# Attention probabilities: transposition moved from TensorE through PSUM to fp16 DMA transposes, with the softmax split steps rescheduled

A Trainium2 kernel in raw Bass, reviewed for correctness before it was run.

## The reference

~~~python
import numpy as np
import jax
import jax.numpy as jnp
def _softmax(x, axis=-1):
    return jax.nn.softmax(x, axis=axis)
def _gelu(x):
    return jax.nn.gelu(x, approximate=True)
def _silu(x):
    return jax.nn.silu(x)
def _sigmoid(x):
    return jax.nn.sigmoid(x)
def _layernorm(x, axis=-1, eps=1e-05):
    m = jnp.mean(x, axis=axis, keepdims=True)
    v = jnp.var(x, axis=axis, keepdims=True)
    return (x - m) / jnp.sqrt(v + eps)
def _scatter_add(tgt, idx, src, axis=0):
    return tgt.at[idx].add(src)
def _segment_sum(src, seg, n):
    return jax.ops.segment_sum(src, seg, n)
kernel_name = 'mk_cond_resid_d2_seqx_r8_5a005d'
def setup_inputs(seed: int=0):
    np.random.seed(seed)
    _w = jnp.asarray
    def _rec_inputs():
        import jax
        import jax.numpy as jnp
        _rk = jax.random.key(seed)
        x = -1.394e-06 + 0.9999 * jax.random.normal(jax.random.fold_in(_rk, 1), (16, 128, 256), jnp.float32)
        _lenS = 128 - jax.random.randint(jax.random.fold_in(_rk, 7), (16,), 0, max(1, 128 // 4) + 1, jnp.int32)
        _lenS2 = 128 - jax.random.randint(jax.random.fold_in(_rk, 8), (16,), 0, max(1, 128 // 4) + 1, jnp.int32)
        cond_2048 = -0.00499425 + 1.0058 * jax.random.normal(jax.random.fold_in(_rk, 11), (16, 256), jnp.float32)
        return (x, cond_2048)
    x, cond_2048 = _rec_inputs()
    def _L0_cond_setup():
        import jax, jax.numpy as jnp
        import numpy as np
        B, T, D = (16, 128, 256)
        key = jax.random.key(seed)
        k0, k1, k2, k3 = jax.random.split(key, 4)
        scale = 1.0 / np.sqrt(D)
        return {'initial_state': jax.random.normal(k0, (B, D), jnp.float32), 'inputs': jax.random.normal(k1, (B, T, D), jnp.float32), 'W_ih': jax.random.normal(k2, (D, 3 * D), jnp.float32) * scale, 'W_hh': jax.random.normal(k3, (D, 3 * D), jnp.float32) * scale, 'b_ih': jnp.zeros((3 * D,), jnp.float32), 'b_hh': jnp.zeros((3 * D,), jnp.float32)}
    _L0_cond_all = _L0_cond_setup()
    _L0_cond_in = {k: v for k, v in _L0_cond_all.items() if k in ('W_ih', 'W_hh', 'b_ih', 'b_hh')}
    del _L0_cond_all
    def _L1_cond_setup():
        import jax, jax.numpy as jnp
        import numpy as np
        DIM = 256
        H = 16
        DH = 128
        INNER = H * DH
        MLP = 4 * DIM
        B, T = (2, 256)
        EPS = 1e-06
        def _ln(x):
            mu = jnp.mean(x, axis=-1, keepdims=True)
            var = jnp.var(x, axis=-1, keepdims=True)
            return (x - mu) * jax.lax.rsqrt(var + EPS)
        key = jax.random.key(seed)
        ks = jax.random.split(key, 12)
        s = 0.02
        return {'x': jax.random.normal(ks[0], (B, T, DIM), jnp.float32), 'timestep_embed': jax.random.normal(ks[1], (B, DIM), jnp.float32), 'ada_w': jax.random.normal(ks[2], (DIM, 6 * DIM), jnp.float32) * s, 'ada_b': jnp.zeros((6 * DIM,), jnp.float32), 'qkv_w': jax.random.normal(ks[3], (DIM, 3 * INNER), jnp.float32) * s, 'qkv_b': jnp.zeros((3 * INNER,), jnp.float32), 'out_w': jax.random.normal(ks[4], (INNER, DIM), jnp.float32) * s, 'out_b': jnp.zeros((DIM,), jnp.float32), 'ffn_w1': jax.random.normal(ks[5], (DIM, MLP), jnp.float32) * s, 'ffn_b1': jnp.zeros((MLP,), jnp.float32), 'ffn_w2': jax.random.normal(ks[6], (MLP, DIM), jnp.float32) * s, 'ffn_b2': jnp.zeros((DIM,), jnp.float32)}
    _L1_cond_all = _L1_cond_setup()
    _L1_cond_in = {k: v for k, v in _L1_cond_all.items() if k in ('ada_w', 'ada_b', 'qkv_w', 'qkv_b', 'out_w', 'out_b', 'ffn_w1', 'ffn_b1', 'ffn_w2', 'ffn_b2')}
    del _L1_cond_all
    return {'x': x, 'cond_2048': cond_2048, 'L0_cond_W_ih': _L0_cond_in['W_ih'], 'L0_cond_W_hh': _L0_cond_in['W_hh'], 'L0_cond_b_ih': _L0_cond_in['b_ih'], 'L0_cond_b_hh': _L0_cond_in['b_hh'], 'L1_cond_ada_w': _L1_cond_in['ada_w'], 'L1_cond_ada_b': _L1_cond_in['ada_b'], 'L1_cond_qkv_w': _L1_cond_in['qkv_w'], 'L1_cond_qkv_b': _L1_cond_in['qkv_b'], 'L1_cond_out_w': _L1_cond_in['out_w'], 'L1_cond_out_b': _L1_cond_in['out_b'], 'L1_cond_ffn_w1': _L1_cond_in['ffn_w1'], 'L1_cond_ffn_b1': _L1_cond_in['ffn_b1'], 'L1_cond_ffn_w2': _L1_cond_in['ffn_w2'], 'L1_cond_ffn_b2': _L1_cond_in['ffn_b2']}
def reference(x, cond_2048, L0_cond_W_ih, L0_cond_W_hh, L0_cond_b_ih, L0_cond_b_hh, L1_cond_ada_w, L1_cond_ada_b, L1_cond_qkv_w, L1_cond_qkv_b, L1_cond_out_w, L1_cond_out_b, L1_cond_ffn_w1, L1_cond_ffn_b1, L1_cond_ffn_w2, L1_cond_ffn_b2):
    import jax
    import jax.numpy as jnp
    def _L0_cond_ref(initial_state, inputs, W_ih, W_hh, b_ih, b_hh):
        import jax, jax.numpy as jnp
        import numpy as np
        B, T, D = (16, 128, 256)
        def cell(h, x):
            gi = x @ W_ih + b_ih
            gh = h @ W_hh + b_hh
            i_r, i_z, i_n = jnp.split(gi, 3, axis=-1)
            h_r, h_z, h_n = jnp.split(gh, 3, axis=-1)
            r = jax.nn.sigmoid(i_r + h_r)
            z = jax.nn.sigmoid(i_z + h_z)
            n = jnp.tanh(i_n + r * h_n)
            h_new = (1.0 - z) * n + z * h
            return (h_new, h_new)
        xs = jnp.swapaxes(inputs, 0, 1)
        _, hs = jax.lax.scan(cell, initial_state, xs)
        return jnp.swapaxes(hs, 0, 1)
    def _L1_cond_ref(x, timestep_embed, ada_w, ada_b, qkv_w, qkv_b, out_w, out_b, ffn_w1, ffn_b1, ffn_w2, ffn_b2):
        import jax, jax.numpy as jnp
        import numpy as np
        DIM = 256
        H = 16
        DH = 128
        INNER = H * DH
        MLP = 4 * DIM
        B, T = (2, 256)
        EPS = 1e-06
        def _ln(x):
            mu = jnp.mean(x, axis=-1, keepdims=True)
            var = jnp.var(x, axis=-1, keepdims=True)
            return (x - mu) * jax.lax.rsqrt(var + EPS)
        Bc, Tc, D = x.shape
        ada = (timestep_embed @ ada_w + ada_b)[:, None, :]
        shift1, scale1, gate1, shift2, scale2, gate2 = jnp.split(ada, 6, axis=-1)
        x1 = _ln(x) * (1.0 + scale1) + shift1
        qkv = (x1 @ qkv_w + qkv_b).reshape(Bc, Tc, 3, H, DH)
        q, k, v = (qkv[:, :, 0], qkv[:, :, 1], qkv[:, :, 2])
        scale = DH ** (-0.5)
        attn = jnp.einsum('bthd,bshd->bhts', q, k) * scale
        attn = jax.nn.softmax(attn, axis=-1)
        attn_out = jnp.einsum('bhts,bshd->bthd', attn, v).reshape(Bc, Tc, INNER)
        attn_out = attn_out @ out_w + out_b
        x = x + gate1 * attn_out
        x2 = _ln(x) * (1.0 + scale2) + shift2
        h = jax.nn.gelu(x2 @ ffn_w1 + ffn_b1, approximate=False)
        x = x + gate2 * (h @ ffn_w2 + ffn_b2)
        return x
    x = x + _L0_cond_ref(cond_2048, x, L0_cond_W_ih, L0_cond_W_hh, L0_cond_b_ih, L0_cond_b_hh)
    x = x + _L1_cond_ref(x, cond_2048, L1_cond_ada_w, L1_cond_ada_b, L1_cond_qkv_w, L1_cond_qkv_b, L1_cond_out_w, L1_cond_out_b, L1_cond_ffn_w1, L1_cond_ffn_b1, L1_cond_ffn_w2, L1_cond_ffn_b2)
    return x
_drawn_inputs = setup_inputs
def setup_inputs(seed=0):
    import zlib
    import numpy as np
    out = dict(_drawn_inputs(seed))
    spreads = {'L0_cond_b_ih': (0.0, 0.1),
     'L0_cond_b_hh': (0.0, 0.1),
     'L1_cond_ada_b': (0.0, 0.684),
     'L1_cond_qkv_b': (0.0, 0.519),
     'L1_cond_out_b': (0.0, 0.538),
     'L1_cond_ffn_b1': (0.0, 0.8),
     'L1_cond_ffn_b2': (0.0, 0.493)}
    factors = {'L1_cond_qkv_w': 3.415, 'L1_cond_ffn_w1': 3.03, 'L1_cond_ffn_w2': 2.818}
    for name, (base, spread) in spreads.items():
        noise = np.random.default_rng([zlib.crc32(name.encode()), seed]).standard_normal(out[name].shape)
        drawn = base * np.exp(spread * noise) if base else spread * noise
        out[name] = jnp.asarray(drawn.astype(out[name].dtype))
    for name, factor in factors.items():
        out[name] = (out[name] * factor).astype(out[name].dtype)
    return out
~~~

## The kernel before

This version passed the check below.

Parts that the change does not touch are left out, as marked.

~~~python
import concourse.bass as bass
from concourse import mybir
from contextlib import ExitStack
import math
P = 128
B, T, D = 16, 128, 256
KD = D // P
GATES = 3 * D
GM = GATES // P
H, DH = 16, 128
INNER = H * DH
MLP = 4 * D
FM = MLP // P
ADA = 6 * D // P
QUAD = 4
NG = B // QUAD
N = QUAD * T
BS = 8
NBL = T // BS
GB = KD * B
assert BS * B == P
EPS = 1e-6
SCALE = DH ** -0.5
WCOLS = (3 * INNER * KD + H * D + KD * MLP + FM * D)
PB = 4
PC = WCOLS // (NBL * PB)
assert PC * PB * NBL == WCOLS
GK = 32 + 2 * GM
HEADS = NG * H
LAG = 3
TILES = NG * FM
HALF = N // 2
ROWS_AT, BACK_AT = 13, 17
FORWARD, BACK = {5: 0, 6: 1}, {9: 0, 10: 1}
HIGH = {13: 0, 14: 1}
BI, BH, BA, BQ = 0, GM, 2 * GM, 2 * GM + ADA
BV = BQ + 2 * H
BO = BQ + 3 * H
B1 = BO + KD
B2 = B1 + FM
NB = B2 + KD
SH1, SC1, G1, SH2, SC2, G2 = (i * KD for i in range(6))
def build(nc, x, cols_in, gate_rows, W_ih, W_hh, ada_a, ada_r, ada_b, weights, out):
    f32, f16 = mybir.dt.float32, mybir.dt.float16
    ALU, ACT, AX = mybir.AluOpType, mybir.ActivationFunctionType, mybir.AxisListType
    ctx = ExitStack()
    with ctx:
        def sb(name, shape, dt=f32, scope=ctx):
            return scope.enter_context(nc.sbuf_tensor(name, shape, dt))
        def sem(name):
            return ctx.enter_context(nc.semaphore(name))
# ... lines 52 to 106 left out
        rstd = sb("rstd", [P, QUAD])
        veps = sb("veps", [P, QUAD])
        tin = sb("tin", [P, QUAD, KD, T])
        nat0 = sb("nat0", [P, QUAD, D])
        xn = sb("xn", [P, QUAD, D])
        yf = sb("yf", [P, QUAD, KD, T])
        qT_hi = sb("qT_hi", [P, N], f16)
        qT_lo = sb("qT_lo", [P, N], f16)
        kT_hi = sb("kT_hi", [P, N], f16)
        kT_lo = sb("kT_lo", [P, N], f16)
        v_hi = sb("v_hi", [P, 2, N], f16)
        v_lo = sb("v_lo", [P, 2, N], f16)
        pT_hi = sb("pT_hi", [P, N], f16)
        pT_lo = sb("pT_lo", [P, N], f16)
        aT_hi = sb("aT_hi", [P, 2, N], f16)
        aT_lo = sb("aT_lo", [P, 2, N], f16)
        prob = sb("prob", [P, QUAD, T])
        pn = sb("pn", [P, 2, QUAD, T])
        mx = sb("mx", [P, QUAD])
        nmx = sb("nmx", [P, QUAD])
        den = sb("den", [P, QUAD])
        rden = sb("rden", [P, QUAD])
        gated = sb("gated", [P, KD, QUAD, T])
        hf = sb("hf", [P, 2, N])
        hid_hi = sb("hid_hi", [P, 2, N], f16)
        hid_lo = sb("hid_lo", [P, 2, N], f16)
        yT = sb("yT", [P, NG, QUAD, KD, T])
        bank = [ctx.enter_context(nc.psum_tensor(f"bank{i}", [P, 512], f32)) for i in range(8)]
        bT = small[:, 0:NB]
        cond_row = small[:, NB:NB + GB]
        condT = cond_row.rearrange("p (k b) -> p k b", k=KD)
        condR = small[:, NB + GB:NB + GB + GB * BS].rearrange("p (k r) -> p k r", k=KD)
        AT_O = KD * 3 * INNER
# ... lines 140 to 144 left out
        w2_hi, w2_lo = (w[:, AT_2:WCOLS].rearrange("p (m c) -> p m c", m=FM) for w in (w_hi, w_lo))
        def sems(names):
            return [sem(n) for n in names.split()]
        stage_in = sems("stage_in0 stage_in1")
# ... lines 149 to 151 left out
        (grow_in, small_in, adaw_in, rest_in, ident0, ident_ok, const_ok, zero_ok, table_ok, state_ok,
         wih_h, wih_l, whh_h, whh_l, gpair0, ghi_ok, gpair_ok, sel_ok, selrz_ok, pick_ok, rows_mm, rows_ok,
         ada_mm, ada_add, ada_ok, piece_hi, piece_lo) = sems(
             "grow_in small_in adaw_in rest_in ident0 ident_ok const_ok zero_ok table_ok state_ok "
             "wih_h wih_l whh_h whh_l gpair0 ghi_ok gpair_ok sel_ok selrz_ok pick_ok rows_mm rows_ok "
             "ada_mm ada_add ada_ok piece_hi piece_lo")
        (r_mm, hn_mm, z_mm, r_ok, z_ok, n_ok, npre_ok, u_ok, hhi_ok, h32_ok, hlo_ok) = sems(
            "r_mm hn_mm z_mm r_ok z_ok n_ok npre_ok u_ok hhi_ok h32_ok hlo_ok")
        xt_hi, xt_lo = sems("xt_hi xt_lo")
        xr_ok, lb_T, lb_st, lb_ag, lb_ve, lb_r, lb_a, lb_b, lb_B, lb_hi, lb_lo = sems(
            "xr_ok lb_T lb_st lb_ag lb_ve lb_r lb_a lb_b lb_B lb_hi lb_lo")
        (ln_in, ln_ag, ln_p, ln_nat, ln_T, ln_st, ln_ve, ln_rstd, ln_xn, ln_B, ln_y, ln_hi, ln_lo) = sems(
            "ln_in ln_ag ln_p ln_nat ln_T ln_st ln_ve ln_rstd ln_xn ln_B ln_y ln_hi ln_lo")
        (q_mm, k_mm, v_mm, s_mm, p_T, a_mm, o_mm, q_h, k_h, v_h, q_l, k_l, v_l, s_mx, s_nm, s_exp, s_rd, s_pn,
         p_h, p_l, a_h, a_l, o_gated, o_res) = sems(
             "q_mm k_mm v_mm s_mm p_T a_mm o_mm q_h k_h v_h q_l k_l v_l s_mx s_nm s_exp s_rd s_pn "
             "p_h p_l a_h a_l o_gated o_res")
        (f_up, f_gelu, f_hi, f_lo, f_down, rest_a, rest_ok, f_out) = sems(
            "f_up f_gelu f_hi f_lo f_down rest_a rest_ok f_out")
        y_out = sem("y_out")
        block = ctx.enter_context(nc.Block())
        halves = (slice(0, GATES // 2), slice(GATES // 2, GATES))
        r_bank, z_bank, n_bank = (bank[0], bank[3]), (bank[1], bank[6]), (bank[2], bank[7])
        r_cols, z_cols = ([ps[:, 0:BS * GB].rearrange("p (t j) -> p t j", t=BS) for ps in pair]
                          for pair in (r_bank, z_bank))
        n_cols = [ps[:, :].rearrange("p (t j s) -> p t j s", t=BS, s=2) for ps in n_bank]
        row_ps, back_ps = bank[5][:, 0:D], bank[5][:, D:2 * D].rearrange("p (k c) -> p k c", k=KD)
        xr_v = xr[:, :, :, :].rearrange("p k n (b t) -> p k b n t", b=B)
        def by_block(ap):
            return ap.rearrange("p j (n t) -> p j n t", t=BS)
        @block.sync
        def _(sp):
            def load_x(n):
                sp.dma_start(x32[:, n % 4, :, :], x[n, :, :, :]).then_inc(x_in[n % 4], 16)
            def load_pieces(r):
                sp.dma_start(stage[:, r % 2, :], weights[:, r * PB * PC:(r + 1) * PB * PC]).then_inc(stage_in[r % 2], 16)
            sp.dma_start(grow[:, :], gate_rows).then_inc(grow_in, 16)
            sp.dma_start(small[:, :], cols_in).then_inc(small_in, 16)
            for n in range(3):
                load_x(n)
            load_pieces(0)
            sp.dma_start(adaw[:, :, :], ada_a).then_inc(adaw_in, 16)
            sp.dma_start(adab[:, :], ada_b[0:2 * D].unsqueeze(0).broadcast_to([P, 2 * D])).then_inc(adaw_in, 16)
            for r in range(NBL - 1):
                if r > 0:
                    sp.wait_ge(piece_lo, r * PB)
                load_pieces(r + 1)
                if r + 3 < NBL:
                    if r > 0:
                        sp.wait_ge(xr_ok, 2 * r)
                    load_x(r + 3)
                if r == 2:
                    sp.dma_start(adar[:, :, :], ada_r).then_inc(rest_in, 16)
            for g in range(NG - 1):
                sp.wait_ge(f_out, g * QUAD + QUAD)
                sp.dma_start(out[:, g, :, :, :], yT[:, g, :, :, :]).then_inc(y_out, 16)
            for j in range(QUAD):
                sp.wait_ge(f_out, (NG - 1) * QUAD + j + 1)
                sp.dma_start(out[:, NG - 1, j, :, :], yT[:, NG - 1, j, :, :]).then_inc(y_out, 16)
            sp.wait_ge(y_out, 16 * (NG - 1 + QUAD))
        @block.gpsimd
        def _(pool):
            nc.gpsimd.memset(ident[:, :], 0.0).then_inc(ident0, 1)
            pool.wait_ge(ident0, 1)
            nc.gpsimd.affine_select(out=ident[:, :], in_=ident[:, :], compare_op=ALU.not_equal, fill=1.0, base=0,
                                    pattern=[[-1, P]], channel_multiplier=1).then_inc(ident_ok, 1)
            pool.wait_ge(ident_ok, 1)
            nc.gpsimd.tensor_copy(ident16[:, :], ident[:, :]).then_inc(const_ok, 1)
            nc.gpsimd.memset(nhalf[:, :], -0.5).then_inc(const_ok, 1)
            add, sub, gtt = ALU.add, ALU.subtract, nc.gpsimd.tensor_tensor
            gtt(sel[:, :], ident[0:GK, 0:2 * GM], ident[0:GK, 32:32 + 2 * GM], add).then_inc(sel_ok, 1)
            pool.wait_ge(sel_ok, 1)
            gtt(selrz[:, :], sel[:, 0:4], sel[:, GM:GM + 4], add).then_inc(selrz_ok, 1)
# ... lines 225 to 229 left out
            nc.gpsimd.tensor_copy(pick[:, 0:2 * GB].rearrange("p (m b) -> p m b", b=B),
                                  selrz[:, :].unsqueeze(2).broadcast_to([GK, 4, B])).then_inc(pick_ok, 1)
            def piece_low(j, t1):
                pool.wait_ge(piece_hi, j + 1)
# ... lines 234 to 255 left out
            def norm_in(g):
                pool.wait_ge(o_res, g + 1)
                if g > 0:
                    pool.wait_ge(ln_T, g)
# ... lines 260 to 269 left out
            def sum_rest(g):
                quad = slice(g * QUAD, (g + 1) * QUAD)
                pool.wait_ge(o_res, g + 1)
                for k in range(KD):
                    gtt(xr_v[:, k, quad, :, :], xr_v[:, k, quad, :, :],
                        by_block(gb2[:, k, quad].unsqueeze(2).broadcast_to([P, QUAD, T])), add).then_inc(rest_a, 1)
                pool.wait_ge(rest_a, g * KD + KD)
                for k in range(KD):
# ... lines 278 to 289 left out
        def _(pe):
            def product(ps, w, a, start, stop):
                mm = nc.tensor.matmul
                mm(ps, w[0], a[0], start=start, stop=False, skip_group_check=True)
# ... lines 294 to 424 left out
            def norm_pair(g, back, pair):
# ... lines 426 to 429 left out
                for i in range(2 * KD):
                    j, k = 2 * pair + i // KD, i % KD
                    src = xn[:, j, k * P:(k + 1) * P] if back else tin[:, j, k, :]
                    mm = nc.tensor.transpose(bank[4][:, i * P:(i + 1) * P], src, ident[:, :])
                mm.then_inc(ln_B if back and pair else ln_T if pair else ln_p, 1)
            def project_out(d):
                g, head = d // H, d % H
                pe.wait_ge(a_l, d + 1)
                if g > 0 and head == 0:
                    pe.wait_ge(o_gated, g)
                for k in range(KD):
                    w = slice(head * D + k * P, head * D + (k + 1) * P)
                    mm = product(bank[6 + k][:, :], (wo_hi[:, w], wo_lo[:, w]), (aT_hi[:, d % 2, :], aT_lo[:, d % 2, :]),
                                 head == 0, head == H - 1)
                if head == H - 1:
                    mm.then_inc(o_mm, 1)
            def turn(d):
                pe.wait_ge(s_pn, d + 1)
                for j in range(QUAD):
                    mm = nc.tensor.transpose(bank[4][:, j * T:(j + 1) * T], pn[:, d % 2, j, :], ident[:, :])
                mm.then_inc(p_T, 1)
            def tall(d, which, free, ready):
                g, head = d // H, d % H
                if d == 0:
                    mm = first_head(which, last, False)
                else:
                    pe.wait_ge(free, d)
                    w = slice((which * H + head) * DH, (which * H + head + 1) * DH)
                    for k in range(KD):
                        mm = product(bank[which][:, :], (wq_hi[:, k, w], wq_lo[:, k, w]),
                                     (y_hi[:, k, g * QUAD:(g + 1) * QUAD, :], y_lo[:, k, g * QUAD:(g + 1) * QUAD, :]),
                                     k == 0, k == KD - 1)
                mm.then_inc(ready, 1)
# ... lines 463 to 466 left out
            def values(d):
                g, head = d // H, d % H
                if d > 0:
                    pe.wait_ge(v_l, d)
                w = slice((2 * H + head) * DH, (2 * H + head + 1) * DH)
                for j in range(QUAD):
                    for k in range(KD):
                        mm = product(bank[2][:, j * DH:(j + 1) * DH],
                                     (y_hi[:, k, g * QUAD + j, :], y_lo[:, k, g * QUAD + j, :]),
                                     (wq_hi[:, k, w], wq_lo[:, k, w]), j == 0 and k == 0, k == KD - 1)
                mm.then_inc(v_mm, 1)
            def scores(d):
                pe.wait_ge(q_l, d + 1)
                pe.wait_ge(k_l, d + 1)
                if d > 0:
                    pe.wait_ge(s_exp, d)
                for j in range(QUAD):
                    c = slice(j * T, (j + 1) * T)
                    mm = product(bank[3][:, c], (qT_hi[:, c], qT_lo[:, c]), (kT_hi[:, c], kT_lo[:, c]),
                                 j == 0, True)
                mm.then_inc(s_mm, 1)
            def attend(d):
                pe.wait_ge(p_l, d + 1)
                for j in range(QUAD):
                    c = slice(j * T, (j + 1) * T)
                    mm = product(bank[5][:, c], (v_hi[:, d % 2, c], v_lo[:, d % 2, c]), (pT_hi[:, c], pT_lo[:, c]),
                                 j == 0, True)
                mm.then_inc(a_mm, 1)
            def up(t):
                g, m = t // FM, t % FM
                quad = slice(g * QUAD, (g + 1) * QUAD)
                if m == 0:
                    pe.wait_ge(ln_lo, g + 1)
                if t > 1:
                    pe.wait_ge(f_gelu, t - 1)
                w = slice(m * P, (m + 1) * P)
                for k in range(KD):
                    mm = product(bank[m % 2][:, :], (w1_hi[:, k, w], w1_lo[:, k, w]),
                                 (y_hi[:, k, quad, :], y_lo[:, k, quad, :]), k == 0, k == KD - 1)
                mm.then_inc(f_up, 1)
# ... lines 507 to 526 left out
                    pe.wait_ge(f_lo, TILES + half)
                    for k in range(KD):
                        mm = down_half(FM - 1, k, half)
                    mm.then_inc(f_down, 1)
            for d in range(HEADS):
                g, i = d // H, d % H
                if d == 1:
                    pe.wait_ge(piece_lo, NBL * PB)
                if g > 0 and i - 1 in FORWARD:
                    pe.wait_ge(ln_nat, 4 * (g - 1) + FORWARD[i - 1] + 1)
                if g > 0 and i - 1 in BACK:
                    pe.wait_ge(ln_nat, 4 * (g - 1) + BACK[i - 1] + 3)
                if d > 1:
                    turn(d - 2)
                if d == 0 or d > 2:
                    queries(d)
                if d >= LAG and not (g > 0 and i == LAG):
                    project_out(d - LAG)
                keys(d)
                if d > 1:
                    attend(d - 2)
                if g > 0 and i in FORWARD:
                    norm_pair(g - 1, False, FORWARD[i])
                if g > 0 and i in BACK:
                    norm_pair(g - 1, True, BACK[i])
                values(d)
                if d < 2:
                    queries(d + 1)
                scores(d)
                if g > 0 and i == LAG:
                    project_out(d - LAG)
            turn(HEADS - 2)
            up(0)
            project_out(HEADS - 3)
            attend(HEADS - 2)
            turn(HEADS - 1)
            up(1)
            project_out(HEADS - 2)
            attend(HEADS - 1)
            down(0)
            up(2)
            project_out(HEADS - 1)
            down(1)
            for t in range(3, TILES):
                up(t)
                down(t - 1)
                if t == ROWS_AT:
                    pe.wait_ge(o_gated, NG)
                    norm_rows(NG - 1)
                elif t == BACK_AT:
# ... lines 577 to 579 left out
        def _(act):
            copy, ident_f = ACT.Copy, ACT.Identity
            for full, w, landed in ((wih32, W_ih, wih_in), (whh32, W_hh, whh_in)):
                for k in range(KD):
                    act.dma_start(full[:, k, :], w[:, k, :]).then_inc(landed[k], 16)
            def x_high(n):
                act.wait_ge(x_in[n % 4], (n // 4 + 1) * 16)
                nc.scalar.activation(xb_hi[:, n % 2, :, :], x32[:, n % 4, :, :], copy).then_inc(xt_hi, 1)
            def y_high(n):
                act.wait_ge(lb_B, n + 1)
                nc.scalar.activation(y_hi[:, :, :, n * BS:(n + 1) * BS],
                                     back_ps.rearrange("p k (b t) -> p k b t", b=B), copy).then_inc(lb_hi, 1)
            def piece_high(j):
                r, i = j // PB, j % PB
                if i == 0:
                    act.wait_ge(stage_in[r % 2], (r // 2 + 1) * 16)
                nc.scalar.activation(w_hi[:, j * PC:(j + 1) * PC], stage[:, r % 2, i * PC:(i + 1) * PC], copy
                                     ).then_inc(piece_hi, 1)
            act.wait_ge(zero_ok, 1)
            nc.scalar.activation(zg[:, :], zr[:, :, 0], ACT.Sigmoid).then_inc(table_ok, 1)
            def gate_high(hi, full, landed, done, k):
                act.wait_ge(landed[k], 16)
                for c in halves:
                    nc.scalar.activation(hi[:, k, c], full[:, k, c], copy).then_inc(done, 1)
            gate_high(wih_hi, wih32, wih_in, wih_h, 0)
            x_high(0)
# ... lines 606 to 608 left out
            for r in range(NBL):
                for s in range(BS):
                    t1 = r * BS + (s + 1)
                    act.wait_ge(r_mm, t1)
                    nc.scalar.activation(zr[:, :, 1], r_cols[r % 2][:, s, :], ACT.Sigmoid).then_inc(r_ok, 1)
                    act.wait_ge(z_mm, t1)
                    nc.scalar.activation(zg[:, :], z_cols[r % 2][:, s, :], ACT.Sigmoid).then_inc(z_ok, 1)
                    nc.scalar.activation(zz[:, :, 1], z_cols[r % 2][:, s, :], ACT.Sigmoid, scale=-1.0)
                    act.wait_ge(npre_ok, t1)
                    nc.scalar.activation(nu[:, :, 0], npre[:, :, 1], ACT.Tanh).then_inc(n_ok, 1)
                    if r == 0 and s == 0:
# ... lines 620 to 627 left out
            def norm_high(g, half):
                act.wait_ge(ln_y, g + 1)
                two = slice(2 * half, 2 * half + 2)
                b = slice(g * QUAD + 2 * half, g * QUAD + 2 * half + 2)
                nc.scalar.activation(y_hi[:, :, b, :].rearrange("p k j t -> p j k t"), yf[:, two, :, :], copy
                                     ).then_inc(ln_hi, 1)
            def gate_out(g, k, seqs=range(QUAD)):
                act.wait_ge(o_mm, g + 1)
                for j in seqs:
                    b = g * QUAD + j
                    op = nc.scalar.activation(gated[:, k, j, :], bank[6 + k][:, j * T:(j + 1) * T], ident_f,
                                              bias=gbo[:, k, b:b + 1], scale=ada[:, G1 + k, b:b + 1])
                if k == KD - 1 and seqs[-1] == QUAD - 1:
                    op.then_inc(o_gated, 1)
            def norm_copy(g, back, pair):
                if pair == 0:
                    act.wait_ge(ln_p, 2 * g + back + 1)
                elif back:
                    act.wait_ge(ln_B, g + 1)
                else:
                    act.wait_ge(ln_T, g + 1)
                nc.scalar.activation(nat0[:, 2 * pair:2 * pair + 2, :], bank[4][:, :].rearrange("p (j d) -> p j d", j=2),
                                     copy).then_inc(ln_nat, 1)
            def prob_high(d):
                act.wait_ge(p_T, d + 1)
                nc.scalar.activation(pT_hi[:, :], bank[4][:, :], copy).then_inc(p_h, 1)
            def softmax(d):
                act.wait_ge(s_nm, d + 1)
                if d > 0:
                    act.wait_ge(s_pn, d)
                for j in range(QUAD):
                    op = nc.scalar.activation(prob[:, j, :], bank[3][:, j * T:(j + 1) * T], ACT.Exp,
                                              bias=nmx[:, j:j + 1], scale=SCALE, accum_out=den[:, j:j + 1])
                op.then_inc(s_exp, 1)
            def query_high(d):
                act.wait_ge(q_mm, d + 1)
                if d > 0:
                    act.wait_ge(s_mm, d)
                nc.scalar.activation(qT_hi[:, :], bank[0][:, :], ident_f,
                                     bias=bT[:, BQ + d % H:BQ + d % H + 1]).then_inc(q_h, 1)
            def key_high(d):
                act.wait_ge(k_mm, d + 1)
                nc.scalar.activation(kT_hi[:, :], bank[1][:, :], ident_f,
                                     bias=bT[:, BQ + H + d % H:BQ + H + d % H + 1]).then_inc(k_h, 1)
            def value_high(d):
                act.wait_ge(v_mm, d + 1)
                nc.scalar.activation(v_hi[:, d % 2, :], bank[2][:, :], copy).then_inc(v_h, 1)
            def attend_high(d):
                act.wait_ge(a_mm, d + 1)
                nc.scalar.activation(aT_hi[:, d % 2, :], bank[5][:, :], ident_f,
                                     bias=bT[:, BV + d % H:BV + d % H + 1]).then_inc(a_h, 1)
            def feed_forward(t, parts=(slice(0, N),)):
                a = t % 2
                act.wait_ge(f_up, t + 1)
                if t > 1:
                    act.wait_ge(f_lo, t - 1)
                    act.wait_ge(f_down, t - 1)
                for i, c in enumerate(parts):
                    nc.scalar.activation(hf[:, a, c], bank[a][:, c], ACT.Gelu,
                                         bias=bT[:, B1 + t % FM:B1 + t % FM + 1]).then_inc(f_gelu, 1)
                    act.wait_ge(f_gelu, t + i + 1)
                    nc.scalar.activation(hid_hi[:, a, c], hf[:, a, c], copy).then_inc(f_hi, 1)
            for d in range(HEADS):
                g, i = d // H, d % H
                if d > 1:
                    prob_high(d - 2)
                if d > 0:
                    softmax(d - 1)
                query_high(d)
                key_high(d)
                if g > 0 and i == LAG - 1:
                    gate_out(g - 1, 0)
                if d > 1:
                    attend_high(d - 2)
                if g > 0 and i in FORWARD:
                    norm_copy(g - 1, False, FORWARD[i])
                if g > 0 and i in BACK:
                    norm_copy(g - 1, True, BACK[i])
                if g > 0 and i in HIGH:
                    norm_high(g - 1, HIGH[i])
                value_high(d)
                if g > 0 and i == LAG - 1:
                    gate_out(g - 1, 1)
            prob_high(HEADS - 2)
            softmax(HEADS - 1)
            feed_forward(0)
            attend_high(HEADS - 2)
            prob_high(HEADS - 1)
            feed_forward(1)
            attend_high(HEADS - 1)
            for t in range(2, TILES - 1):
                feed_forward(t)
                if 4 <= t < 8:
                    gate_out(NG - 1, (t - 4) // 2, range(2 * (t % 2), 2 * (t % 2) + 2))
                elif t in (BACK_AT + 3, BACK_AT + 4):
                    norm_high(NG - 1, t - BACK_AT - 3)
            feed_forward(TILES - 1, (slice(0, HALF), slice(HALF, N)))
        @block.vector
        def _(dve):
            tt, ts, stt = nc.vector.tensor_tensor, nc.vector.tensor_scalar, nc.vector.scalar_tensor_tensor
            copy = nc.vector.tensor_copy
            nc.vector.memset(zz[:, :, :], 0.0)
            nc.vector.memset(zr[:, :, :], 0.0).then_inc(zero_ok, 1)
            nc.vector.memset(gpair[:, :], 0.0).then_inc(gpair0, 1)
            def spread(src, n):
                return src.unsqueeze(2).broadcast_to([P, n, B])
            dve.wait_ge(grow_in, 16)
            copy(ghi[:, :], grow[:, :]).then_inc(ghi_ok, 1)
            dve.wait_ge(gpair0, 1)
            copy(gpair[0:2 * GM, :], grow[0:2 * GM, :])
            dve.wait_ge(ghi_ok, 1)
            tt(gpair[32:GK, :], grow[32:GK, :], ghi[32:GK, :], ALU.subtract).then_inc(gpair_ok, 1)
            dve.wait_ge(small_in, 16)
            copy(hs[:, 1, BS - 1, :, 1], cond_row).then_inc(state_ok, 1)
            copy(h_hi[:, :, 1], cond_row).then_inc(hhi_ok, 1)
            dve.wait_ge(state_ok, 1)
            dve.wait_ge(hhi_ok, 1)
            tt(h_lo[:, :], cond_row, h_hi[:, :, 1], ALU.subtract).then_inc(hlo_ok, 1)
            def gate_low(lo, full, hi, high, done, k):
                for i, c in enumerate(halves):
                    dve.wait_ge(high, 2 * k + i + 1)
                    tt(lo[:, k, c], full[:, k, c], hi[:, k, c], ALU.subtract).then_inc(done, 1)
            def x_low(n):
                dve.wait_ge(xt_hi, n + 1)
                tt(xb_lo[:, n % 2, :, :], x32[:, n % 4, :, :], xb_hi[:, n % 2, :, :], ALU.subtract).then_inc(xt_lo, 1)
            gate_low(wih_lo, wih32, wih_hi, wih_h, wih_l, 0)
            x_low(0)
# ... lines 755 to 770 left out
            def rows_scale(n):
                dve.wait_ge(lb_ag, n + 1)
                dve.wait_ge(rows_ok, 2)
                stt(ra[:, :], row_ps, mvb[:, 0:1], scale_rows[:, :], ALU.subtract, ALU.mult).then_inc(lb_a, 1)
            def rows_shift(n):
                dve.wait_ge(lb_a, n + 1)
                dve.wait_ge(lb_r, n + 1)
                stt(rb[:, :], ra[:, :], rsb[:, :], shift_rows[:, :], ALU.mult, ALU.add).then_inc(lb_b, 1)
            def y_low(n):
                dve.wait_ge(lb_hi, n + 1)
                at = slice(n * BS, (n + 1) * BS)
                tt(y_lo[:, :, :, at], back_ps.rearrange("p k (b t) -> p k b t", b=B), y_hi[:, :, :, at],
                   ALU.subtract).then_inc(lb_lo, 1)
            def row_modulation(half):
                dve.wait_ge(rows_mm, half + 1)
                if half == 0:
                    tt(shift_rows[:, :], bank[5][:, 0:D], adab[:, 0:D], ALU.add).then_inc(rows_ok, 1)
                else:
                    stt(scale_rows[:, :], bank[5][:, D:2 * D], 1.0, adab[:, D:2 * D], ALU.add, ALU.add
                        ).then_inc(rows_ok, 1)
            def modulation_sums():
                dve.wait_ge(ada_mm, 1)
                tt(ada[:, G1:ADA, :], bank[4][:, G1 * B:ADA * B].rearrange("p (m b) -> p m b", b=B),
                   bT[:, BA + G1:BA + ADA].unsqueeze(2).broadcast_to([P, ADA - G1, B]), ALU.add).then_inc(ada_add, 1)
            def modulation_gates():
                dve.wait_ge(ada_add, 1)
# ... lines 797 to 801 left out
            for r in range(NBL):
                for s in range(BS):
# ... lines 804 to 811 left out
                    before = hs[:, 1 - r % 2, BS - 1, :, 1] if s == 0 else hs[:, r % 2, s - 1, :, 1]
                    tt(nu[:, :, 1], zg[:, :], before, ALU.mult).then_inc(u_ok, 1)
                    dve.wait_ge(u_ok, t1)
                    dve.wait_ge(n_ok, t1)
# ... lines 816 to 821 left out
                    dve.wait_ge(h32_ok, t1)
                    tt(h_lo[:, :], hs[:, r % 2, s, :, 1], h_hi[:, :, 1], ALU.subtract).then_inc(hlo_ok, 1)
                    if r > 0 and s in row_work:
                        row_work[s](r - 1)
# ... lines 826 to 850 left out
            def norm_var(g):
                dve.wait_ge(ln_st, g * QUAD + QUAD)
                even_mean, even_m2, odd_mean, odd_m2 = (st6[:, :, i] for i in (1, 2, 4, 5))
                tt(part[:, 0, :], even_mean, odd_mean, ALU.add).then_inc(ln_ag, 1)
                tt(part[:, 1, :], even_mean, odd_mean, ALU.subtract).then_inc(ln_ag, 1)
                tt(part[:, 2, :], even_m2, odd_m2, ALU.add).then_inc(ln_ag, 1)
                dve.wait_ge(ln_ag, g * 6 + 3)
                ts(mean[:, :], part[:, 0, :], 0.5, None, ALU.mult).then_inc(ln_ag, 1)
                stt(msq[:, :], part[:, 1, :], 0.25, part[:, 1, :], ALU.mult, ALU.mult).then_inc(ln_ag, 1)
                ts(mvar[:, :], part[:, 2, :], 1.0 / D, EPS, ALU.mult, ALU.add).then_inc(ln_ag, 1)
                dve.wait_ge(ln_ag, g * 6 + 6)
                tt(veps[:, :], msq[:, :], mvar[:, :], ALU.add).then_inc(ln_ve, 1)
            def norm_scale(g):
                dve.wait_ge(ln_rstd, g + 1)
# ... lines 865 to 881 left out
                    op.then_inc(ln_y, 1)
            def score_max(d):
                dve.wait_ge(s_mm, d + 1)
                nc.vector.reduce_max(mx[:, :], bank[3][:, :].rearrange("p (j s) -> p j s", j=QUAD),
                                     AX.X).then_inc(s_mx, 1)
                dve.wait_ge(s_mx, d + 1)
                nc.vector.tensor_scalar_mul(nmx[:, :], mx[:, :], -SCALE).then_inc(s_nm, 1)
            def value_low(d):
                dve.wait_ge(v_h, d + 1)
                tt(v_lo[:, d % 2, :], bank[2][:, :], v_hi[:, d % 2, :], ALU.subtract).then_inc(v_l, 1)
            def prob_low(d):
                dve.wait_ge(p_h, d + 1)
                tt(pT_lo[:, :], bank[4][:, :], pT_hi[:, :], ALU.subtract).then_inc(p_l, 1)
            def softmax(d):
                dve.wait_ge(s_exp, d + 1)
                nc.vector.reciprocal(rden[:, :], den[:, :]).then_inc(s_rd, 1)
                dve.wait_ge(s_rd, d + 1)
                tt(pn[:, d % 2, :, :], prob[:, :, :], rden[:, :].unsqueeze(2).broadcast_to([P, QUAD, T]),
                   ALU.mult).then_inc(s_pn, 1)
            def query_low(d):
                dve.wait_ge(q_h, d + 1)
                stt(qT_lo[:, :], bank[0][:, :], bT[:, BQ + d % H:BQ + d % H + 1], qT_hi[:, :], ALU.add,
                    ALU.subtract).then_inc(q_l, 1)
            def key_low(d):
                dve.wait_ge(k_h, d + 1)
                stt(kT_lo[:, :], bank[1][:, :], bT[:, BQ + H + d % H:BQ + H + d % H + 1], kT_hi[:, :], ALU.add,
                    ALU.subtract).then_inc(k_l, 1)
            def attend_low(d):
                dve.wait_ge(a_h, d + 1)
                stt(aT_lo[:, d % 2, :], bank[5][:, :], bT[:, BV + d % H:BV + d % H + 1], aT_hi[:, d % 2, :], ALU.add,
                    ALU.subtract).then_inc(a_l, 1)
            def residual(g):
                quad = slice(g * QUAD, (g + 1) * QUAD)
                dve.wait_ge(o_gated, g + 1)
                for k in range(KD):
                    op = tt(by_block(xr2[:, k, quad, :]), by_block(gated[:, k, :, :]), xr_v[:, k, quad, :, :], ALU.add)
                op.then_inc(o_res, 1)
            def feed_forward(t, parts=(slice(0, N),)):
                for i, c in enumerate(parts):
                    dve.wait_ge(f_hi, t + i + 1)
                    tt(hid_lo[:, t % 2, c], hf[:, t % 2, c], hid_hi[:, t % 2, c], ALU.subtract).then_inc(f_lo, 1)
            def sum_group(g, seqs):
                dve.wait_ge(f_down, (g + 1) * FM + (seqs[0] // 2 if g == NG - 1 else 0))
# ... lines 925 to 929 left out
                            total = bank[2 + g % 2 * 2 + k][:, j * T:(j + 1) * T]
                        else:
                            total = bank[4 + j // 2 * 2 + k][:, j % 2 * T:(j % 2 + 1) * T]
                        op = stt(yT[:, g, j, k, :].rearrange("p (n t) -> p n t", t=BS),
                                 total.rearrange("p (n t) -> p n t", t=BS),
                                 ada[:, G2 + k, b:b + 1], xr_v[:, k, b, :, :], ALU.mult, ALU.add)
                    op.then_inc(f_out, 1)
            for d in range(HEADS):
                g, i = d // H, d % H
                if d > 0:
                    score_max(d - 1)
                    value_low(d - 1)
                if d > 1:
                    prob_low(d - 2)
                if d > 0:
                    softmax(d - 1)
                query_low(d)
                key_low(d)
                if d > 1:
                    attend_low(d - 2)
                if g > 0 and i == LAG:
                    residual(g - 1)
                elif g > 0 and i == 7:
                    norm_stats(g - 1)
                    norm_var(g - 1)
                elif g > 0 and i == 8:
                    norm_scale(g - 1)
                elif g > 0 and i in (11, 12):
                    norm_modulate(g - 1, range(2 * (i - 11), 2 * (i - 11) + 2))
            score_max(HEADS - 1)
            value_low(HEADS - 1)
            prob_low(HEADS - 2)
            softmax(HEADS - 1)
            feed_forward(0)
            attend_low(HEADS - 2)
            prob_low(HEADS - 1)
            feed_forward(1)
            attend_low(HEADS - 1)
            for t in range(2, TILES - 1):
                feed_forward(t)
                if t >= FM and t % FM < 2:
                    sum_group(t // FM - 1, range(2 * (t % FM), 2 * (t % FM) + 2))
                elif t == FM + 2:
                    residual(NG - 1)
                elif t == ROWS_AT:
                    norm_stats(NG - 1)
                elif t == ROWS_AT + 1:
                    norm_var(NG - 1)
# ... lines 978 to 984 left out
def kernel(**inputs):
# ... lines 986 to 1015 left out
    for name, value in host.items():
        v = _np.ascontiguousarray(value)
        arrays[f"in_{name}"] = v
        args.append(nc.dram_tensor(f"in_{name}", v.shape, mybir.dt.from_np(v.dtype), kind="ExternalInput").ap())
    args.append(nc.dram_tensor("out", (P, NG, QUAD, KD, T), mybir.dt.float32, kind="ExternalOutput").ap())
# ... lines 1021 to 1025 left out
~~~

## The change

The change frees TensorE and PSUM bank 4 from transposing each head's softmax probabilities. ScalarE and VectorE now split the normalised row-major `pn` into fp16 halves `p_hi` and `p_lo`, and the SP queue transposes each half straight into `pT_hi` and `pT_lo` with `dma_start_transpose`. The splits run one head earlier than before, so the DMA latency is hidden behind the next head's query, key and value work. `attend` then waits for both transposes on the new semaphore `p_turn`.

~~~diff
--- before.py
+++ after.py
@@ -115,14 +115,16 @@
         kT_hi = sb("kT_hi", [P, N], f16)
         kT_lo = sb("kT_lo", [P, N], f16)
         v_hi = sb("v_hi", [P, 2, N], f16)
         v_lo = sb("v_lo", [P, 2, N], f16)
-        pT_hi = sb("pT_hi", [P, N], f16)
-        pT_lo = sb("pT_lo", [P, N], f16)
+        pT_hi = sb("pT_hi", [P, QUAD, T], f16)
+        pT_lo = sb("pT_lo", [P, QUAD, T], f16)
         aT_hi = sb("aT_hi", [P, 2, N], f16)
         aT_lo = sb("aT_lo", [P, 2, N], f16)
         prob = sb("prob", [P, QUAD, T])
-        pn = sb("pn", [P, 2, QUAD, T])
+        pn = sb("pn", [P, N])
+        p_hi = sb("p_hi", [P, N], f16)
+        p_lo = sb("p_lo", [P, N], f16)
         mx = sb("mx", [P, QUAD])
         nmx = sb("nmx", [P, QUAD])
         den = sb("den", [P, QUAD])
         rden = sb("rden", [P, QUAD])
@@ -161,12 +163,12 @@
         xr_ok, lb_T, lb_st, lb_ag, lb_ve, lb_r, lb_a, lb_b, lb_B, lb_hi, lb_lo = sems(
             "xr_ok lb_T lb_st lb_ag lb_ve lb_r lb_a lb_b lb_B lb_hi lb_lo")
         (ln_in, ln_ag, ln_p, ln_nat, ln_T, ln_st, ln_ve, ln_rstd, ln_xn, ln_B, ln_y, ln_hi, ln_lo) = sems(
             "ln_in ln_ag ln_p ln_nat ln_T ln_st ln_ve ln_rstd ln_xn ln_B ln_y ln_hi ln_lo")
-        (q_mm, k_mm, v_mm, s_mm, p_T, a_mm, o_mm, q_h, k_h, v_h, q_l, k_l, v_l, s_mx, s_nm, s_exp, s_rd, s_pn,
-         p_h, p_l, a_h, a_l, o_gated, o_res) = sems(
-             "q_mm k_mm v_mm s_mm p_T a_mm o_mm q_h k_h v_h q_l k_l v_l s_mx s_nm s_exp s_rd s_pn "
-             "p_h p_l a_h a_l o_gated o_res")
+        (q_mm, k_mm, v_mm, s_mm, a_mm, o_mm, q_h, k_h, v_h, q_l, k_l, v_l, s_mx, s_nm, s_exp, s_rd, s_pn,
+         p_h, p_l, p_turn, a_h, a_l, o_gated, o_res) = sems(
+             "q_mm k_mm v_mm s_mm a_mm o_mm q_h k_h v_h q_l k_l v_l s_mx s_nm s_exp s_rd s_pn "
+             "p_h p_l p_turn a_h a_l o_gated o_res")
         (f_up, f_gelu, f_hi, f_lo, f_down, rest_a, rest_ok, f_out) = sems(
             "f_up f_gelu f_hi f_lo f_down rest_a rest_ok f_out")
         y_out = sem("y_out")
         block = ctx.enter_context(nc.Block())
@@ -201,8 +203,16 @@
                         sp.wait_ge(xr_ok, 2 * r)
                     load_x(r + 3)
                 if r == 2:
                     sp.dma_start(adar[:, :, :], ada_r).then_inc(rest_in, 16)
+            def turn(d):
+                for half_ok, src, dst in ((p_h, p_hi, pT_hi), (p_l, p_lo, pT_lo)):
+                    sp.wait_ge(half_ok, d + 1)
+                    if d > 0:
+                        sp.wait_ge(a_mm, d)
+                    sp.dma_start_transpose(dst[:, :, :], src[:, :]).then_inc(p_turn, 16)
+            for d in range(HEADS):
+                turn(d)
             for g in range(NG - 1):
                 sp.wait_ge(f_out, g * QUAD + QUAD)
                 sp.dma_start(out[:, g, :, :, :], yT[:, g, :, :, :]).then_inc(y_out, 16)
             for j in range(QUAD):
@@ -442,13 +452,8 @@
                     mm = product(bank[6 + k][:, :], (wo_hi[:, w], wo_lo[:, w]), (aT_hi[:, d % 2, :], aT_lo[:, d % 2, :]),
                                  head == 0, head == H - 1)
                 if head == H - 1:
                     mm.then_inc(o_mm, 1)
-            def turn(d):
-                pe.wait_ge(s_pn, d + 1)
-                for j in range(QUAD):
-                    mm = nc.tensor.transpose(bank[4][:, j * T:(j + 1) * T], pn[:, d % 2, j, :], ident[:, :])
-                mm.then_inc(p_T, 1)
             def tall(d, which, free, ready):
                 g, head = d // H, d % H
                 if d == 0:
                     mm = first_head(which, last, False)
@@ -485,13 +490,13 @@
                     mm = product(bank[3][:, c], (qT_hi[:, c], qT_lo[:, c]), (kT_hi[:, c], kT_lo[:, c]),
                                  j == 0, True)
                 mm.then_inc(s_mm, 1)
             def attend(d):
-                pe.wait_ge(p_l, d + 1)
+                pe.wait_ge(p_turn, 32 * (d + 1))
                 for j in range(QUAD):
                     c = slice(j * T, (j + 1) * T)
-                    mm = product(bank[5][:, c], (v_hi[:, d % 2, c], v_lo[:, d % 2, c]), (pT_hi[:, c], pT_lo[:, c]),
-                                 j == 0, True)
+                    mm = product(bank[5][:, c], (v_hi[:, d % 2, c], v_lo[:, d % 2, c]),
+                                 (pT_hi[:, j, :], pT_lo[:, j, :]), j == 0, True)
                 mm.then_inc(a_mm, 1)
             def up(t):
                 g, m = t // FM, t % FM
                 quad = slice(g * QUAD, (g + 1) * QUAD)
@@ -535,10 +540,8 @@
                 if g > 0 and i - 1 in FORWARD:
                     pe.wait_ge(ln_nat, 4 * (g - 1) + FORWARD[i - 1] + 1)
                 if g > 0 and i - 1 in BACK:
                     pe.wait_ge(ln_nat, 4 * (g - 1) + BACK[i - 1] + 3)
-                if d > 1:
-                    turn(d - 2)
                 if d == 0 or d > 2:
                     queries(d)
                 if d >= LAG and not (g > 0 and i == LAG):
                     project_out(d - LAG)
@@ -554,13 +557,11 @@
                     queries(d + 1)
                 scores(d)
                 if g > 0 and i == LAG:
                     project_out(d - LAG)
-            turn(HEADS - 2)
             up(0)
             project_out(HEADS - 3)
             attend(HEADS - 2)
-            turn(HEADS - 1)
             up(1)
             project_out(HEADS - 2)
             attend(HEADS - 1)
             down(0)
@@ -648,10 +649,12 @@
                     act.wait_ge(ln_T, g + 1)
                 nc.scalar.activation(nat0[:, 2 * pair:2 * pair + 2, :], bank[4][:, :].rearrange("p (j d) -> p j d", j=2),
                                      copy).then_inc(ln_nat, 1)
             def prob_high(d):
-                act.wait_ge(p_T, d + 1)
-                nc.scalar.activation(pT_hi[:, :], bank[4][:, :], copy).then_inc(p_h, 1)
+                act.wait_ge(s_pn, d + 1)
+                if d > 0:
+                    act.wait_ge(p_turn, 32 * d)
+                nc.scalar.activation(p_hi[:, :], pn[:, :], copy).then_inc(p_h, 1)
             def softmax(d):
                 act.wait_ge(s_nm, d + 1)
                 if d > 0:
                     act.wait_ge(s_pn, d)
@@ -688,13 +691,13 @@
                     act.wait_ge(f_gelu, t + i + 1)
                     nc.scalar.activation(hid_hi[:, a, c], hf[:, a, c], copy).then_inc(f_hi, 1)
             for d in range(HEADS):
                 g, i = d // H, d % H
-                if d > 1:
-                    prob_high(d - 2)
                 if d > 0:
                     softmax(d - 1)
                 query_high(d)
+                if d > 0:
+                    prob_high(d - 1)
                 key_high(d)
                 if g > 0 and i == LAG - 1:
                     gate_out(g - 1, 0)
                 if d > 1:
@@ -707,13 +710,12 @@
                     norm_high(g - 1, HIGH[i])
                 value_high(d)
                 if g > 0 and i == LAG - 1:
                     gate_out(g - 1, 1)
-            prob_high(HEADS - 2)
             softmax(HEADS - 1)
+            prob_high(HEADS - 1)
             feed_forward(0)
             attend_high(HEADS - 2)
-            prob_high(HEADS - 1)
             feed_forward(1)
             attend_high(HEADS - 1)
             for t in range(2, TILES - 1):
                 feed_forward(t)
@@ -890,14 +892,14 @@
                 dve.wait_ge(v_h, d + 1)
                 tt(v_lo[:, d % 2, :], bank[2][:, :], v_hi[:, d % 2, :], ALU.subtract).then_inc(v_l, 1)
             def prob_low(d):
                 dve.wait_ge(p_h, d + 1)
-                tt(pT_lo[:, :], bank[4][:, :], pT_hi[:, :], ALU.subtract).then_inc(p_l, 1)
+                tt(p_lo[:, :], pn[:, :], p_hi[:, :], ALU.subtract).then_inc(p_l, 1)
             def softmax(d):
                 dve.wait_ge(s_exp, d + 1)
                 nc.vector.reciprocal(rden[:, :], den[:, :]).then_inc(s_rd, 1)
                 dve.wait_ge(s_rd, d + 1)
-                tt(pn[:, d % 2, :, :], prob[:, :, :], rden[:, :].unsqueeze(2).broadcast_to([P, QUAD, T]),
+                tt(pn[:, :].rearrange("p (j t) -> p j t", j=QUAD), prob[:, :, :], rden[:, :].unsqueeze(2).broadcast_to([P, QUAD, T]),
                    ALU.mult).then_inc(s_pn, 1)
             def query_low(d):
                 dve.wait_ge(q_h, d + 1)
                 stt(qT_lo[:, :], bank[0][:, :], bT[:, BQ + d % H:BQ + d % H + 1], qT_hi[:, :], ALU.add,
@@ -938,13 +940,13 @@
                 g, i = d // H, d % H
                 if d > 0:
                     score_max(d - 1)
                     value_low(d - 1)
-                if d > 1:
-                    prob_low(d - 2)
                 if d > 0:
                     softmax(d - 1)
                 query_low(d)
+                if d > 0:
+                    prob_low(d - 1)
                 key_low(d)
                 if d > 1:
                     attend_low(d - 2)
                 if g > 0 and i == LAG:
@@ -957,13 +959,12 @@
                 elif g > 0 and i in (11, 12):
                     norm_modulate(g - 1, range(2 * (i - 11), 2 * (i - 11) + 2))
             score_max(HEADS - 1)
             value_low(HEADS - 1)
-            prob_low(HEADS - 2)
             softmax(HEADS - 1)
+            prob_low(HEADS - 1)
             feed_forward(0)
             attend_low(HEADS - 2)
-            prob_low(HEADS - 1)
             feed_forward(1)
             attend_low(HEADS - 1)
             for t in range(2, TILES - 1):
                 feed_forward(t)
~~~

## The check

The check is the build for the chip, then a run in the instruction-level simulator with its race detector on. The run must end, and the outputs must be finite and agree with the reference within bounds. The ways it can end:

A. it passes
B. a data race: two accesses to the same memory (SBUF, PSUM or DRAM) that nothing orders, a PSUM bank conflict among them
C. a semaphore race: a wait that different increments can meet, or an increment or clear that is not ordered with a wait and can change what the wait sees
D. deadlock or hang: instructions wait on each other for ever, whether the build finds the cycle, the simulator stops, or the run times out
E. NaN or inf turns up in an output or on the way
F. wrong values: finite, but they differ from the reference by more than the check allows
G. a read of memory that was never written or still holds another tile's data, or an access out of bounds
H. the build refuses the kernel: no space, an operand or instruction that the hardware rules do not allow, or a check of the builder such as low-precision accumulation
I. the chip stops the program with an error

## The review, before the run

**Counts on `p_turn`.** Each `turn(d)` adds 2 × 16, and `attend(d)` waits for `32 * (d + 1)`. The hi and lo DMAs share the semaphore. `turn(d+1)` needs `p_h >= d+2`, and `prob_high(d+1)` first waits for `p_turn >= 32*(d+1)`. No later increment can therefore stand in for an unfinished one. Safe; the final value is 2048.

**`p_hi`, `p_lo`, `pn`, now single buffers.**
- `prob_high(d)` waits for all of turn d-1, which also waited for `p_l >= d`. The DMA and VectorE reads of `p_hi` are over.
- `prob_low(d)` follows `p_h >= d+1`, so the old lo transpose has finished with `p_lo`.
- VectorE rewrites `pn` in `softmax(d)` after its own `prob_low(d-1)`, which waited for `p_h >= d`. ScalarE's read is done.

**`pT_hi`, `pT_lo`.** SP waits for `a_mm >= d` before rewriting, and TensorE reads after `p_turn`. Safe.

**Layout.** Assuming the blockwise transpose semantics the call appears to rely on, `dst[s, j, t] = src[t, j*128+s]`, which is what `pT_hi[:, j, :]` needs. The operands are 2-byte with 128 partitions, an SBUF destination and an SP issue, so they meet the Trainium skill's DMA page limits. All transposes are on one stream. SBUF use is unchanged: `pn` loses 2 KiB per partition and `p_hi` plus `p_lo` add 2 KiB.

**Deadlock.** `prob_high(d-1)` in trip d needs turn d-2, hence `attend(d-3)` in TensorE's trip d-1, which precedes `scores(d-1)`. The tail is also acyclic: turn 63 needs `attend(62)`, whose only wait of its own is for turn 62. SP's weight loads come before the turns and its stores after them.

**Numerics.** The hi/lo split is the same as before, and a transpose does not change values.

**Bank 5, the least trusted place.** `attend` writes `bank[5]`; `attend_high` and `attend_low` read it. No wait in `attend` names `a_l`.

In the old code `attend(d-2)` waited for `p_l >= d-1`. `prob_low(d-2)` stood in VectorE's trip d, after `attend_low(d-3)` in trip d-1, so that wait also released bank 5.

In the new code `prob_low(d-2)` stands in trip d-1, before `key_low(d-1)` and before `attend_low(d-3)`. `p_turn` therefore says nothing about the last readers of bank 5.

On most trips `project_out(d - LAG)` comes first on TensorE, and its `pe.wait_ge(a_l, d + 1)` becomes `a_l >= d-2`, which covers the reads. The tail is covered in the same way by `project_out(61)` and `project_out(62)`. The exception is `if d >= LAG and not (g > 0 and i == LAG)`: at d = 19, 35 and 51 that call moves behind `scores(d)`.

At d = 19, TensorE passes these before `attend(17)`:
- the query and key bank releases, `q_l` and `k_l` at 19 (`query_low(18)` and `key_low(18)`, both ahead of `attend_low(16)`);
- `p_turn >= 576`, that is turn 17, which needs `p_h >= 18`, `p_l >= 18` and `a_mm >= 17`.

The waits of trip 18 (`v_l >= 18`, `s_exp >= 18`, `a_l >= 16`) do not reach it either. `attend_high(16)` is in ScalarE's trip 18 after `prob_high(17)`, `key_high(18)` and, because i = 2 there, `gate_out(0, 0)`. `attend_low(16)` follows that.

Nothing orders these two reads of bank 5 before the matmuls of `attend(17)`, whose first has `start` set. Four extra activations delay the reads on exactly this trip, so the gap is narrow in time as well. The Trainium skill's PSUM page treats a TensorE write against a ScalarE or VectorE read of one bank and quadrant as a collision.

**Other banks.** Banks 0 to 3 keep explicit releases (`q_l`, `k_l`, `v_l`, `s_exp`). Bank 4 keeps its `ln_nat` waits. `aT_hi` and `aT_lo` are released by TensorE program order before `a_mm`.

Chances: A 8%, B 79%, C 2%, D 2%, E 0.5%, F 2%, G 0.5%, H 5%, I 1%.
Forecast: B

## The result

The version failed with a data race.

~~~text
PsumBankConflict: PSUM bank conflict (core 0): PE WRITE(bank5) and the earlier DVE READ(bank5) both use PSUM bank 5, partitions 0-31, and nothing orders them: the earlier instruction is DVE instruction #970 and engine PE is only synchronized with DVE instructions through #969. Two engines may not access one 2048-byte PSUM bank within the same 32-partition quadrant at the same time, reads included and whether or not their bytes overlap (here partitions 0-127 on DVE and 0-127 on PE): the bank is one single-ported RAM per partition and the hardware does not arbitrate. On trn2 the NEFF runs to completion and NRT reports TRAINIUM_NC_ERROR_TYPE_PSUM_COLLISION (NRT_EXEC_COMPLETED_WITH_ERR, code 1004), a colliding read can return corrupted data and a colliding Activation or DVE write is mostly dropped; measured for every pairing of a PE write, an Activation read or write and a DVE read or write in one block, clean across quadrants and across banks. Order the two with a semaphore wait, or put them on different banks. (neuron-cc's scheduler fences such pairs, in a pass concourse does not run; Tile serializes the accesses to each PSUM bank.)
Prior Instruction I-16375 : DVE TensorScalarPtr wait:S[a_h]>=17 out=[dt.float16@aT_lo_set:[[1024, 128], [1, 512]]] in=[dt.float32@bank5_set:[[512, 128], [1, 512]], dt.float32@small_set+56:[[372, 128], [1, 1]], dt.float16@aT_hi_set:[[1024, 128], [1, 512]]] op0=AluOpType.add reverse0=False op1=AluOpType.subtract reverse1=False apply_transpose=False is_tensor_scalar_addr=False is_scalar_tensor_tensor=True is_tensor_tensor_scan=False negate_second_output=False  update:S[a_l]++1
Current Instruction I-7839 :  PE Matmult wait:S[p_turn]>=576 out=[dt.float32@bank5_set:[[512, 128], [1, 128]]] in=[dt.float16@pT_hi_set:[[512, 128], [1, 128]], dt.float16@v_hi_set+512:[[1024, 128], [1, 128]]] start_tensor_calc=True stop_tensor_calc=False tile_size=(128, 128) tile_position=(0, 0) 
~~~

## The repair

A later version passed the same check. Against the failing version:

~~~diff
--- before.py
+++ after.py
@@ -486,18 +486,20 @@
                 if d > 0:
                     pe.wait_ge(s_exp, d)
                 for j in range(QUAD):
                     c = slice(j * T, (j + 1) * T)
                     mm = product(bank[3][:, c], (qT_hi[:, c], qT_lo[:, c]), (kT_hi[:, c], kT_lo[:, c]),
                                  j == 0, True)
                 mm.then_inc(s_mm, 1)
             def attend(d):
                 pe.wait_ge(p_turn, 32 * (d + 1))
+                if d > 0:
+                    pe.wait_ge(a_l, d)
                 for j in range(QUAD):
                     c = slice(j * T, (j + 1) * T)
                     mm = product(bank[5][:, c], (v_hi[:, d % 2, c], v_lo[:, d % 2, c]),
                                  (pT_hi[:, j, :], pT_lo[:, j, :]), j == 0, True)
                 mm.then_inc(a_mm, 1)
             def up(t):
                 g, m = t // FM, t % FM
                 quad = slice(g * QUAD, (g + 1) * QUAD)
                 if m == 0:
@@ -689,21 +691,21 @@
                     nc.scalar.activation(hf[:, a, c], bank[a][:, c], ACT.Gelu,
                                          bias=bT[:, B1 + t % FM:B1 + t % FM + 1]).then_inc(f_gelu, 1)
                     act.wait_ge(f_gelu, t + i + 1)
                     nc.scalar.activation(hid_hi[:, a, c], hf[:, a, c], copy).then_inc(f_hi, 1)
             for d in range(HEADS):
                 g, i = d // H, d % H
                 if d > 0:
                     softmax(d - 1)
                 query_high(d)
+                key_high(d)
                 if d > 0:
                     prob_high(d - 1)
-                key_high(d)
                 if g > 0 and i == LAG - 1:
                     gate_out(g - 1, 0)
                 if d > 1:
                     attend_high(d - 2)
                 if g > 0 and i in FORWARD:
                     norm_copy(g - 1, False, FORWARD[i])
                 if g > 0 and i in BACK:
                     norm_copy(g - 1, True, BACK[i])
                 if g > 0 and i in HIGH:
@@ -938,21 +940,21 @@
                     op.then_inc(f_out, 1)
             for d in range(HEADS):
                 g, i = d // H, d % H
                 if d > 0:
                     score_max(d - 1)
                     value_low(d - 1)
                 if d > 0:
                     softmax(d - 1)
                 query_low(d)
+                key_low(d)
                 if d > 0:
                     prob_low(d - 1)
-                key_low(d)
                 if d > 1:
                     attend_low(d - 2)
                 if g > 0 and i == LAG:
                     residual(g - 1)
                 elif g > 0 and i == 7:
                     norm_stats(g - 1)
                     norm_var(g - 1)
                 elif g > 0 and i == 8:
                     norm_scale(g - 1)
~~~

## Which parts matter

Each of these was run through the same check:

- only the part of the repair at lines 495 to 495 (from `for j in range(QUAD):`) of the failing version: passed the check
- only the part of the repair at lines 698 to 700 (from `if d > 0:`) of the failing version: failed with a data race, as before
- only the part of the repair at lines 947 to 949 (from `if d > 0:`) of the failing version: failed with a data race, as before

## Why

**Fault.** Bank 5 is written by `attend` on TensorE and read by `attend_high` and `attend_low`. `attend` named no release of that bank. In the failing version its only wait was `pe.wait_ge(p_turn, 32 * (d + 1))`.

Before the change, `attend(d-2)` waited for `p_l >= d-1`. `prob_low(d-2)` ran in VectorE's trip d, after `attend_low(d-3)` of trip d-1. The wait for the probabilities therefore also released bank 5, by queue order alone. The change moved `prob_low(d - 1)` into trip d ahead of `key_low(d)` and `attend_low(d - 2)`. From then on, neither `p_l` nor `p_turn` says anything about the last read of the bank.

On most trips `project_out(d - LAG)` runs on TensorE before `attend(d - 2)` and waits for `a_l >= d-2`, which is the release needed. The condition `if d >= LAG and not (g > 0 and i == LAG)` moves that call behind `scores(d)` at d = 19, 35 and 51.

**Arithmetic of the message.** `wait:S[p_turn]>=576` is 32 × 18, so the matmul is the first of `attend(17)`, in trip 19. Its `v_hi_set+512` agrees with 17 % 2 = 1. `wait:S[a_h]>=17` on an instruction writing `aT_lo_set` is `attend_low(16)`, in VectorE's trip 18.

Before `attend(17)`, TensorE has waited for `k_l >= 19`, which is `key_low(18)`. The loop places that directly before `attend_low(16)`. This fits "only synchronized with DVE instructions through #969" against #970, though no instruction listing is shown. The next wait on TensorE that covers it, `v_l >= 19` in `values(19)`, comes after `attend(17)`.

ScalarE's read in `attend_high(16)` is open in the same way by the code: it follows `key_high(18)` and `gate_out(0, 0)`. The message names only the VectorE pair.

**Repair.** The lines that remove the fault are in `attend`:

- `if d > 0:`
- `pe.wait_ge(a_l, d)`

For d = 17 the wait needs `a_l >= 17`, the increment of `attend_low(16)`. That instruction waited for `a_h >= 17`, so ScalarE's read is finished as well. This part alone passed the check. It is a cure, because for every head after the first it waits for the completion of the bank's last reader, whatever the neighbouring calls do.

It closes no cycle. `attend_low(16)` needs `attend_high(16)`, which needs `a_mm >= 17` from `attend(16)`, earlier in TensorE's order.

Moving `prob_high(d - 1)` after `key_high(d)`, and `prob_low(d - 1)` after `key_low(d)`, has nothing to do with the fault. Each move alone failed with the data race as before, and in both the split still precedes the attend read of the same trip.

**Not settled.** Trips 35 and 51 have the same gap by the code, but the report stops at the first pair. No run shows both moves together without the wait. No run shows what the moves gain in time.

## On a chip

It can do harm on a chip: the Trainium skill's PSUM page says a TensorE write that meets a VectorE or ScalarE read in one bank and quadrant raises a collision error, and that the colliding read mostly gets wrong data. The code also allows `attend(17)` to overwrite bank 5 before head 16 has been read. Whether the accesses really meet depends on timing, and no chip run is shown.

## The review in hindsight

The forecast and the mechanism were both right, down to the pair of instructions. The deciding step was to ask of bank 5 which wait in `attend` names its last reader: "No wait in `attend` names `a_l`." The review then found what had released the bank before (`p_l` through VectorE's queue order). It also found what still covered most trips (`project_out`) and the one condition that takes that cover away.

Working out d = 19 with real semaphore values gave `p_turn >= 576` and `attend_low(16)`; the tool message shows the first as it stands and the second through `a_h>=17`. Carrying the check through the tail, where `project_out(61)` and `project_out(62)` cover the last two heads, kept the claim to three trips.

One remark was not backed: "so the gap is narrow in time as well" rests on counting four extra activations, with no timing shown. The race does not need it, since the tool message objects that "nothing orders them" and states no distance in time.

## What to carry to other kernels

When a step is moved earlier in an engine's queue, list every wait on its semaphore and ask what else that wait used to release through queue order. A wait for input data may have been the only release of an output PSUM bank. Let each writer of a bank wait for that bank's last reader on every engine that reads it (one semaphore covers several readers where the last one itself waited for the others, as `attend_low` waits on `a_h`), and check the trips where a conditional moves a neighbouring call that happened to hold such a wait.
